# A decoder layer: Toeplitz gated mixing, cross-attention and top-two routed experts

A Trainium2 kernel in Tile, and a series of changes to it. Each change is traced through the code, then its result is given.

The kernel takes 800 tokens as seven row tiles `xs` and runs a gated tap mixing, a masked cross-attention per group of 100 tokens, and a feed-forward stage in which each token goes to two of eight experts. `route` scatters token rows into the DRAM buffer `xg`, and `rank_experts` sorts the experts by load into `order` and picks `plan`, the first entry of `PLANS` that holds the loads. A five-way `Switch` then runs `sparse` with that plan, or `dense` when no plan fits. In `sparse`, expert weights turn through twelve `wbuf` tiles, token rows and columns alternate in `rbuf` and `xbuf`, gates and token numbers use four entries of `gbuf` and `tbuf`, and `give` adds results into `z` by indirect DMA. PE follows code order under `manual_schedule`; elsewhere, dependencies recorded from each tile's accesses order writers and readers, and slots bound how far work runs ahead.

## The inputs

The reference program's inputs, by name, type and shape:

~~~text
x: float32 [8, 100, 512]
ctx_1024: float32 [8, 722, 512]
L0_attn_key: float32 [1024, 4, 512]
L0_attn_value: float32 [1024, 4, 512]
L0_attn_u_w: float32 [1024, 512]
L0_attn_u_b: float32 [1024]
L0_attn_v_w: float32 [1024, 512]
L0_attn_v_b: float32 [1024]
L0_attn_o_w: float32 [512, 1024]
L0_attn_o_b: float32 [512]
L0_attn_pos: float32 [8, 1023]
L0_attn_zero: float32 [8, 1]
L0_attn_neg: float32 [8, 1023]
L0_xattn_Wq: float32 [512, 512]
L0_xattn_bq: float32 [512]
L0_xattn_Wk: float32 [512, 512]
L0_xattn_bk: float32 [512]
L0_xattn_Wv: float32 [512, 512]
L0_xattn_bv: float32 [512]
L0_xattn_Wo: float32 [512, 512]
L0_xattn_bo: float32 [512]
L0_ffn_W1: float32 [8, 2048, 512]
L0_ffn_W2: float32 [8, 512, 2048]
L0_ffn_Wr: float32 [8, 512]
~~~

## The kernel

This version passes the check below.

~~~python
import math
from contextlib import ExitStack, contextmanager
import concourse.bass as bass
import concourse.tile as tile
from concourse import mybir
from concourse.masks import make_identity
from concourse._compat import with_exitstack
F32 = mybir.dt.float32
BF16 = mybir.dt.bfloat16
I32 = mybir.dt.int32
AF = mybir.ActivationFunctionType
ALU = mybir.AluOpType
AX = mybir.AxisListType
PE = mybir.EngineType.PE
ACT = mybir.EngineType.Activation
DVE = mybir.EngineType.DVE
POOL = mybir.EngineType.Pool
P = 128
NG = 8
LG = 100
T = NG * LG
HT = T // 2
NT = 7
LT = T - (NT - 1) * P
D = 512
DC = D // P
NH = 8
NHX = 16
DH = D // NHX
NE = 8
NQ = 4
NLAG = 2 * NG - 1
MASKED = -1.0e30
CAP = 256
SLOTS = NE * CAP
ST = CAP // P
NF = 16
PLANS = (
    (240, 240, 240, 240, 208, 192, 160, 128),
    (208,) * NE,
    (256, 256, 240, 224, 192, 176, 144, 128),
    (CAP,) * NE,
)
NP = len(PLANS)
FAR = 1.0e6
GATE = D
NUM = GATE + NE
RW = 528
@with_exitstack
def decoder_kernel(
    ctx: ExitStack,
    tc: tile.TileContext,
    x: bass.AP,
    ctxt: bass.AP,
    taps: bass.AP,
    uw: bass.AP,
    vw: bass.AP,
    ow: bass.AP,
    ub: bass.AP,
    vb: bass.AP,
    ob: bass.AP,
    wq: bass.AP,
    wk: bass.AP,
    wv: bass.AP,
    wo: bass.AP,
    bq: bass.AP,
    bk: bass.AP,
    bv: bass.AP,
    bo: bass.AP,
    w1: bass.AP,
    w2: bass.AP,
    wr: bass.AP,
    out: bass.AP,
):
    nc = tc.nc
    const = ctx.enter_context(tc.tile_pool(name="const", bufs=1))
    ring = ctx.enter_context(tc.tile_pool(name="ring", bufs=8))
    main = ctx.enter_context(tc.tile_pool(name="main", bufs=1))
    dram = ctx.enter_context(tc.tile_pool(name="dram", bufs=1, space=bass.MemoryType.DRAM))
    psum = {}
    @contextmanager
    def banks(name, ones, twos):
        with tc.tile_pool(name=f"ps1{name}", bufs=ones, space=bass.MemoryType.PSUM) as p1, \
                tc.tile_pool(name=f"ps2{name}", bufs=twos, space=bass.MemoryType.PSUM) as p2:
            psum[1], psum[2] = p1, p2
            yield
    def bank1(name):
        return psum[1].tile([P, D], F32, tag="b1", name=name)
    def bank2(name):
        return psum[2].tile([P, 2, D], F32, tag="b2", name=name)
    def weights(src, name):
        w = ring.tile([P, DC, D], F32, tag="w", name=name)
        nc.sync.dma_start(w, src)
        return w
    def cols(g):
        return slice(g * LG, (g + 1) * LG)
    def half(h):
        return slice(h * HT, (h + 1) * HT)
    def size(t):
        return P if t < NT - 1 else LT
    def toks(t):
        return slice(t * P, t * P + size(t))
    xrows = x.rearrange("g p d -> (g p) d")
    orows = out.rearrange("g p d -> (g p) d")
    idx = main.tile([P, 2, NT], I32, tag="idx", name="idx")
    order = main.tile([1, NE], I32, tag="order", name="order")
    plan = main.tile([1, 1], I32, tag="plan", name="plan")
    place = main.tile([P, NE, NE], F32, tag="place", name="place")
    front = ctx.enter_context(ExitStack())
    kvp = front.enter_context(tc.tile_pool(name="kvp", bufs=1))
    ctx_s = kvp.tile([P, DC, T], F32, tag="ctx_s", name="ctx_s")
    wk_s = ring.tile([P, DC, D], F32, tag="w", name="wk_s")
    nc.sync.dma_start(wk_s[:, 0, :], wk[:, 0, :])
    nc.sync.dma_start(ctx_s[:, 0, :], ctxt[:, 0, :])
    nc.sync.dma_start(wk_s[:, 1:, :], wk[:, 1:, :])
    nc.sync.dma_start(ctx_s[:, 1:, :], ctxt[:, 1:, :])
    xs = main.tile([P, NT, RW], F32, tag="xs", name="xs")
    for a, b in ((0, 4), (4, 6)):
        nc.sync.dma_start(
            xs[:, a:b, :D], xrows[a * P : b * P].rearrange("(t p) d -> p t d", p=P)
        )
    nc.sync.dma_start(xs[:LT, NT - 1, :D], xrows[toks(NT - 1)])
    ident = const.tile([P, P], F32, tag="ident", name="ident")
    make_identity(nc, ident)
    def small(shape, src, name, pool=const):
        t = pool.tile(shape, F32, tag=name, name=name)
        nc.gpsimd.dma_start(t, src)
        return t
    bk_s = small([P, DC], bk, "bk_s")
    vb_s = small([P, NH], vb, "vb_s")
    ub_s = small([P, NH], ub, "ub_s")
    taps_s = small([P, NH * NLAG], taps.rearrange("h k -> (h k)").partition_broadcast(P), "taps_s")
    ob_s = small([P, D], ob.partition_broadcast(P), "ob_s", kvp)
    bv_s = small([LG, D], bv.partition_broadcast(LG), "bv_s", kvp)
    bo_s = small([P, D], bo.partition_broadcast(P), "bo_s", kvp)
    bq_s = small([P, DC], bq, "bq_s")
    wr_s = small([P, DC, NE], wr, "wr_s")
    root = const.tile([P, 2, 4], F32, tag="root", name="root")
    nc.vector.memset(root[:, 0, :], 0.5)
    nc.vector.memset(root[:, 1, :], -0.5)
    eps_s = const.tile([P, 1], F32, tag="eps_s", name="eps_s")
    nc.vector.memset(eps_s, 1e-5)
    ones = const.tile([P, P], F32, tag="ones", name="ones")
    nc.vector.memset(ones, 1.0)
    ident_b = const.tile([LG, LG], BF16, tag="ident_b", name="ident_b")
    nc.vector.tensor_copy(ident_b, ident[:LG, :LG])
    mask = const.tile([LG, LG], BF16, tag="mask", name="mask")
    nc.gpsimd.memset(mask, 0.0)
    nc.gpsimd.affine_select(
        out=mask, in_=mask, compare_op=ALU.is_ge, fill=MASKED, base=0,
        pattern=[[-1, LG]], channel_multiplier=1,
    )
    mask4 = mask.unsqueeze(1).to_broadcast([LG, DC, LG])
    low = const.tile([P, NE, NE], F32, tag="low", name="low")
    nc.gpsimd.memset(low, 1.0)
    nc.gpsimd.affine_select(
        out=low, in_=low, compare_op=ALU.is_gt, fill=0.0, base=0,
        pattern=[[1, NE], [-1, NE]], channel_multiplier=0,
    )
    before = const.tile([P, P], F32, tag="before", name="before")
    nc.gpsimd.memset(before, 1.0)
    nc.gpsimd.affine_select(
        out=before, in_=before, compare_op=ALU.is_gt, fill=0.0, base=0,
        pattern=[[1, P]], channel_multiplier=-1,
    )
    first = const.tile([P, NE], F32, tag="first", name="first")
    cum = const.tile([P, NE], F32, tag="cum", name="cum")
    for e in range(NE):
        nc.vector.memset(first[:, e : e + 1], float(e * CAP))
    nc.vector.tensor_scalar_mul(cum, first, 1.0 / P)
    nums = const.tile([P, NE], F32, tag="nums", name="nums")
    room = const.tile([1, NP, NE], F32, tag="room", name="room")
    for e in range(NE):
        nc.vector.memset(nums[:, e : e + 1], float(e))
        for p in range(NP):
            nc.vector.memset(room[:, p, e : e + 1], float(PLANS[p][e]))
    limit = const.tile([P, NE], F32, tag="limit", name="limit")
    nc.vector.tensor_scalar_add(limit, first, float(CAP))
    number = const.tile([P, NT], I32, tag="number", name="number")
    nc.gpsimd.iota(number, pattern=[[P, NT]], base=0, channel_multiplier=1)
    nc.gpsimd.memset(xs[:, :, GATE:], 0.0)
    nc.gpsimd.tensor_copy(xs[:, :, NUM], number)
    xg = dram.tile([SLOTS, RW], F32, tag="xg", name="xg")
    z = dram.tile([T, D], F32, tag="z", name="z")
    empty = kvp.tile([P, RW], F32, tag="empty", name="empty")
    nc.vector.memset(empty, 0.0)
    nc.vector.memset(empty[:, NUM : NUM + 1], FAR)
    def to_columns(src, dst, t, name, copy):
        n = size(t)
        pt = bank1(name).rearrange("p (c t) -> p c t", c=DC)
        for c in range(DC):
            nc.tensor.transpose(pt[:, c, :n], src[:n, c * P : (c + 1) * P], ident[:n, :n])
        copy(dst[:, :, toks(t)], pt[:, :, :n])
    def norm(t, name, work, engine):
        n = size(t)
        row = xs[:n, t, :D]
        st = work.tile([P, 6], F32, tag="st", name=f"st_{name}_{t}")
        nc.vector.bn_stats(st[:n], row)
        mv = work.tile([P, 2], F32, tag="mv", name=f"mv_{name}_{t}")
        nc.vector.bn_aggr(mv[:n], st[:n])
        rs = work.tile([P, 1], F32, tag="rs", name=f"rs_{name}_{t}")
        nc.vector.tensor_scalar_add(rs[:n], mv[:n, 1:2], 1e-5)
        nc.gpsimd.tensor_tensor(rs[:n], rs[:n], root[:n, 1, :1], ALU.pow)
        engine.tensor_scalar(row, row, mv[:n, 0:1], rs[:n], ALU.subtract, ALU.mult)
    with front:
        vx = kvp.tile([LG, NG, D], F32, tag="vx", name="vx")
        kt = kvp.tile([P, DC, T], F32, tag="mid", name="kt")
        with tc.tile_pool(name="work_a", bufs=2) as work, banks("a", 4, 2):
            pk = [[bank1(f"pk_{o}_{t}") for t in range(2)] for o in range(2)]
            for o in range(2, DC):
                two = bank2(f"pk_{o}")
                pk.append([two[:, t, :] for t in range(2)])
            def key(o, c):
                for t in range(2):
                    nc.tensor.matmul(
                        pk[o][t][:, :HT], wk_s[:, c, o * P : (o + 1) * P], ctx_s[:, c, half(t)],
                        start=(c == 0), stop=(c == DC - 1),
                    )
            xt = main.tile([P, DC, T], F32, tag="xt", name="xt")
            ss = const.tile([P, NT], F32, tag="ss", name="ss")
            nc.vector.memset(ss, 1.0)
            xns = [work.tile([P, D], F32, tag="xn", name=f"xn_{t}", bufs=NT) for t in range(NT)]
            batches = (range(4), range(4, NT))
            def roots(tiles):
                s4 = ss[:, tiles[0] : tiles[-1] + 1]
                nc.vector.tensor_scalar_mul(s4, s4, 1.0 / D)
                nc.gpsimd.tensor_tensor(s4, s4, root[:, 0, : len(tiles)], ALU.pow)
                nc.vector.tensor_scalar_add(s4, s4, 1e-8)
                nc.vector.reciprocal(s4, s4)
            def scaled(tiles):
                for t in tiles:
                    n = size(t)
                    nc.vector.tensor_scalar_mul(xns[t][:n], xs[:n, t, :D], ss[:n, t : t + 1])
            def key_out(o, t, scalar):
                dst, src, bias = kt[:, o, half(t)], pk[o][t][:, :HT], bk_s[:, o : o + 1]
                if scalar:
                    nc.scalar.activation(dst, src, AF.Identity, bias=bias)
                else:
                    nc.vector.tensor_scalar_add(dst, src, bias)
            with tc.manual_schedule(engines={POOL}):
                with tc.manual_schedule(engines={PE, DVE, ACT}):
                    for o in range(DC):
                        key(o, 0)
                    for o in range(DC):
                        for c in range(1, DC):
                            key(o, c)
                        if o == 0:
                            key_out(0, 0, False)
                            key_out(0, 1, False)
                            for tiles in batches:
                                for t in tiles:
                                    n = size(t)
                                    nc.scalar.activation(
                                        xns[t][:n], xs[:n, t, :D], AF.Square, accum_out=ss[:n, t : t + 1]
                                    )
                        if o == 1:
                            key_out(1, 0, False)
                            key_out(1, 1, False)
                            roots(batches[0])
                            scaled(batches[0])
                            roots(batches[1])
                        if o == 2:
                            key_out(2, 0, False)
                            scaled(batches[1])
                            key_out(2, 1, True)
                    for t in range(NT):
                        if t == 2:
                            key_out(3, 0, False)
                            key_out(3, 1, True)
                        to_columns(xns[t], xt, t, f"xnt_{t}", nc.scalar.copy if t % 2 else nc.vector.tensor_copy)
                gt = kvp.tile([P, NH, T], F32, tag="big", name="gt")
                uws, vws = [], []
                for i in range(2):
                    vws.append(weights(vw[i], f"vw_{i}"))
                    uws.append(weights(uw[i], f"uw_{i}"))
                wv_s = weights(wv, "wv_s")
                ows = [weights(ow[i], f"ow_{i}") for i in range(2)]
                nc.sync.dma_start(
                    xg.rearrange("(p s) d -> p s d", p=P),
                    empty.unsqueeze(1).to_broadcast([P, SLOTS // P, RW]),
                )
                def features(w, b, h, name):
                    pf = bank2(f"p{name}_{h}")
                    for t in range(2):
                        for c in range(DC):
                            nc.tensor.matmul(
                                pf[:, t, :HT],
                                w[:, c, (h % 4) * P : (h % 4 + 1) * P],
                                xt[:, c, half(t)],
                                start=(c == 0),
                                stop=(c == DC - 1),
                            )
                    f = work.tile([P, T], F32, tag=name, name=f"{name}_{h}")
                    nc.scalar.activation(
                        f.rearrange("p (t n) -> p t n", t=2), pf[:, :, :HT], AF.Silu, bias=b[:, h : h + 1]
                    )
                    return f
                for h in range(NH):
                    v = features(vws[h // 4], vb_s, h, "v")
                    u = features(uws[h // 4], ub_s, h, "u")
                    y = work.tile([P, T], F32, tag="y", name=f"y_{h}")
                    def tap(k):
                        i = h * NLAG + k + NG - 1
                        return taps_s[:, i : i + 1]
                    nc.vector.tensor_scalar_mul(y, v, tap(0))
                    for k in range(1, NG):
                        n = T - k * LG
                        nc.vector.scalar_tensor_tensor(
                            y[:, k * LG :], v[:, :n], tap(k), y[:, k * LG :], ALU.mult, ALU.add
                        )
                        nc.vector.scalar_tensor_tensor(
                            y[:, :n], v[:, k * LG :], tap(-k), y[:, :n], ALU.mult, ALU.add
                        )
                    nc.gpsimd.tensor_tensor(gt[:, h, :], u, y, ALU.mult)
                    if h < NT:
                        row = xs[: size(h), h, :D]
                        nc.gpsimd.tensor_scalar_mul(row, row, 2.0)
                        nc.gpsimd.tensor_tensor(row, row, ob_s[: size(h)], ALU.add)
            for g in range(NG):
                pv = bank1(f"pv_{g}")
                for c in range(DC):
                    nc.tensor.matmul(
                        pv[:LG], ctx_s[:, c, cols(g)], wv_s[:, c, :], start=(c == 0), stop=(c == DC - 1)
                    )
                nc.vector.tensor_tensor(vx[:, g, :], pv[:LG], bv_s, ALU.add)
            wq_s = weights(wq, "wq_s")
            wo_s = weights(wo, "wo_s")
            x1t = main.tile([P, DC, T], F32, tag="xt", name="x1t")
            def mixed(t):
                n = size(t)
                po = bank1(f"po_{t}")
                for h in range(NH):
                    nc.tensor.matmul(
                        po[:n], gt[:, h, toks(t)], ows[h // 4][:, h % 4, :],
                        start=(h == 0), stop=(h == NH - 1),
                    )
                nc.vector.tensor_tensor(xs[:n, t, :D], po[:n], xs[:n, t, :D], ALU.add)
                norm(t, "a", work, nc.vector)
            def turned(t):
                n = size(t)
                to_columns(xs[:, t, :], x1t, t, f"x1t_{t}", nc.scalar.copy)
                nc.gpsimd.tensor_tensor(xs[:n, t, :D], xs[:n, t, :D], bo_s[:n], ALU.add)
            qa = kvp.tile([P, 2, DC, T], F32, tag="big", name="qa")
            qt, at = qa[:, 0], qa[:, 1]
            def queries(t):
                for o in range(DC):
                    pq = bank1(f"pq_{t}_{o}")
                    for c in range(DC):
                        nc.tensor.matmul(
                            pq[:, :HT], wq_s[:, c, o * P : (o + 1) * P], x1t[:, c, half(t)],
                            start=(c == 0), stop=(c == DC - 1),
                        )
                    nc.scalar.activation(
                        qt[:, o, half(t)], pq[:, :HT], AF.Identity, bias=bq_s[:, o : o + 1]
                    )
            with tc.manual_schedule(engines={PE}):
                for t in range(NT):
                    mixed(t)
                    if t > 0:
                        turned(t - 1)
                queries(0)
                turned(NT - 1)
                queries(1)
        with tc.tile_pool(name="work_b", bufs=2) as work, banks("b", 2, 3):
            scale = 1.0 / math.sqrt(DH)
            def weigh(g, i):
                if i == 0:
                    pr[g] = work.tile([LG, NHX, LG], F32, tag="pr", name=f"pr_{g}", bufs=3)
                sc = bank2(f"sc_{g}_{i}")
                for r2 in range(2):
                    nc.tensor.matmul(
                        sc[:LG, r2, :HT], ident_b, mask4, start=True, stop=False, skip_group_check=True,
                    )
                for c in range(DC):
                    for r2 in range(2):
                        r = 2 * i + r2
                        rows = slice(DH * r, DH * (r + 1))
                        nc.tensor.matmul(
                            sc[:LG, r2, cols(c)], qt[rows, c, cols(g)], kt[rows, c, cols(g)],
                            start=False, stop=True, skip_group_check=True,
                        )
                top = work.tile([LG, 2, DC], F32, tag="top", name=f"top_{g}_{i}", bufs=3)
                s4 = sc[:LG, :, :HT].rearrange("p r (c s) -> p r c s", c=DC)
                nc.vector.tensor_reduce(top, s4, AX.X, ALU.max)
                p8 = pr[g][:, 8 * i : 8 * i + 8, :]
                nc.vector.tensor_tensor(
                    p8.rearrange("p (r c) s -> p r c s", r=2), s4,
                    top.unsqueeze(3).to_broadcast([LG, 2, DC, LG]), ALU.subtract,
                )
                nc.scalar.activation(p8, p8, AF.Exp, scale=scale)
                sums = work.tile([LG, 8], F32, tag="sums", name=f"sums_{g}_{i}", bufs=3)
                nc.vector.tensor_reduce(sums, p8, AX.X, ALU.add)
                nc.vector.reciprocal(sums, sums)
                nc.gpsimd.tensor_tensor(
                    p8, p8, sums.unsqueeze(2).to_broadcast([LG, 8, LG]), ALU.mult
                )
            def turn(g, i):
                if i == 0:
                    prt[g] = work.tile([LG, NHX, LG], F32, tag="prt", name=f"prt_{g}", bufs=2)
                pt = bank2(f"pt_{g}_{i}")
                for k in range(8):
                    nc.tensor.transpose(
                        pt[:LG, k // 4, cols(k % 4)], pr[g][:, 8 * i + k, :], ident[:LG, :LG]
                    )
                nc.scalar.copy(
                    prt[g][:, 8 * i : 8 * i + 8, :].rearrange("p (r c) s -> p r (c s)", r=2),
                    pt[:LG, :, :HT],
                )
            def attend(g):
                av = bank1(f"av_{g}")
                for c in range(DC):
                    for r in range(4):
                        rows = slice(DH * r, DH * (r + 1))
                        nc.tensor.matmul(
                            av[rows, cols(c)],
                            vx[:, g, c * P + DH * r : c * P + DH * (r + 1)],
                            prt[g][:, 4 * r + c, :],
                            start=True, stop=True, skip_group_check=True,
                        )
                nc.scalar.copy(at[:, :, cols(g)], av[:, :HT].rearrange("p (c t) -> p c t", c=DC))
            x2t = main.tile([P, DC, T], F32, tag="xt", name="x2t")
            def project(t, engine):
                n = size(t)
                po = bank1(f"pw_{t}")
                for c in range(DC):
                    nc.tensor.matmul(
                        po[:n], at[:, c, toks(t)], wo_s[:, c, :], start=(c == 0), stop=(c == DC - 1)
                    )
                nc.vector.tensor_tensor(xs[:n, t, :D], po[:n], xs[:n, t, :D], ALU.add)
                norm(t, "b", work, engine)
            sel = work.tile([P, NT, NE], F32, tag="sel", name="sel", bufs=1)
            lgs = {}
            def logits(t, tiles):
                n = size(t)
                to_columns(xs[:, t, :], x2t, t, f"x2t_{t}", nc.scalar.copy)
                nc.scalar.dma_start(z[toks(t), :], xs[:n, t, :D])
                pl = bank1(f"pl_{t}")
                for c in range(DC):
                    nc.tensor.matmul(
                        pl[:n, :NE], x2t[:, c, toks(t)], wr_s[:, c, :], start=(c == 0), stop=(c == DC - 1)
                    )
                if t == tiles[0]:
                    lgs[tiles] = work.tile([P, len(tiles), NE], F32, tag="lg", name=f"lg_{t}")
                    if tiles[-1] == NT - 1:
                        nc.vector.memset(lgs[tiles], 0.0)
                nc.vector.tensor_copy(lgs[tiles][:n, t - tiles[0], :], pl[:n, :NE])
            def rank_experts(ends):
                shape = [P, NE, NE]
                load = work.tile([P, NE], F32, tag="load", name="load", bufs=1)
                nc.vector.tensor_tensor(load, ends, first, ALU.subtract)
                other = load.unsqueeze(1).to_broadcast(shape)
                own = load.unsqueeze(2).to_broadcast(shape)
                eq = work.tile(shape, F32, tag="eq", name="eq", bufs=1)
                nc.vector.tensor_tensor(eq, other, own, ALU.is_equal)
                nc.vector.tensor_tensor(eq, eq, low, ALU.mult)
                more = work.tile(shape, F32, tag="more", name="more", bufs=1)
                nc.vector.tensor_tensor(more, other, own, ALU.is_gt)
                nc.vector.tensor_tensor(more, more, eq, ALU.add)
                rank = work.tile([P, NE], F32, tag="rank", name="rank", bufs=1)
                nc.vector.tensor_reduce(rank, more, AX.X, ALU.add)
                nc.vector.tensor_tensor(
                    place, rank.unsqueeze(1).to_broadcast(shape),
                    nums.unsqueeze(2).to_broadcast(shape), ALU.is_equal,
                )
                one = [1, NE, NE]
                pick = work.tile(one, F32, tag="pick", name="pick", bufs=1)
                nc.vector.tensor_tensor(
                    pick, place[:1], nums[:1].unsqueeze(1).to_broadcast(one), ALU.mult
                )
                red = work.tile([1, NE], F32, tag="kth", name="kth", bufs=1)
                nc.vector.tensor_reduce(red, pick, AX.X, ALU.add)
                nc.vector.tensor_copy(order, red)
                nc.vector.tensor_tensor(
                    pick, place[:1], load[:1].unsqueeze(1).to_broadcast(one), ALU.mult
                )
                sorted_loads = work.tile([1, NE], F32, tag="sorted", name="sorted", bufs=1)
                nc.vector.tensor_reduce(sorted_loads, pick, AX.X, ALU.add)
                over = work.tile([1, NP, NE], F32, tag="over", name="over", bufs=1)
                nc.vector.tensor_tensor(
                    over, sorted_loads.unsqueeze(1).to_broadcast([1, NP, NE]), room, ALU.is_gt
                )
                full = work.tile([1, NP], F32, tag="full", name="full", bufs=1)
                nc.vector.tensor_reduce(full, over, AX.X, ALU.max)
                nc.vector.scalar_tensor_tensor(full, full, float(NP), nums[:1, :NP], ALU.mult, ALU.add)
                nc.vector.tensor_scalar(full, full, float(NP), None, ALU.min)
                best = work.tile([1, 1], F32, tag="best", name="best", bufs=1)
                nc.vector.tensor_reduce(best, full, AX.X, ALU.min)
                nc.vector.tensor_copy(plan, best)
            def route(tiles):
                m, a = len(tiles), tiles[0]
                lg = lgs[tiles]
                name = f"{a}"
                def over_experts(t):
                    return t.unsqueeze(2).to_broadcast([P, m, NE])
                def over_tiles(t, k=m):
                    return t.unsqueeze(1).to_broadcast([t.shape[0], k, NE])
                red = work.tile([P, m], F32, tag="red", name=f"red_{name}")
                ex = work.tile([P, m, NE], F32, tag="ex", name=f"ex_{name}")
                nc.vector.tensor_reduce(red, lg, AX.X, ALU.max)
                nc.vector.tensor_tensor(ex, lg, over_experts(red), ALU.subtract)
                nc.scalar.activation(ex, ex, AF.Exp)
                rk = work.tile([P, m, NE, NE], F32, tag="rk", name=f"rk_{name}", bufs=1)
                tie = work.tile([P, m, NE, NE], F32, tag="tie", name=f"tie_{name}", bufs=1)
                other = lg.unsqueeze(2).to_broadcast([P, m, NE, NE])
                own = lg.unsqueeze(3).to_broadcast([P, m, NE, NE])
                nc.vector.tensor_tensor(tie, other, own, ALU.is_equal)
                nc.vector.tensor_tensor(
                    tie.rearrange("p g e f -> p g (e f)"),
                    tie.rearrange("p g e f -> p g (e f)"),
                    low.rearrange("p e f -> p (e f)").unsqueeze(1).to_broadcast([P, m, NE * NE]),
                    ALU.mult,
                )
                nc.vector.tensor_tensor(rk, other, own, ALU.is_gt)
                nc.vector.tensor_tensor(rk, rk, tie, ALU.add)
                s = sel[:, a : a + m, :]
                nc.vector.tensor_reduce(s, rk, AX.X, ALU.add)
                nc.vector.tensor_scalar(s, s, 2.0, None, ALU.is_lt)
                pc = bank1(f"pc_{name}")
                whole = m if tiles[-1] < NT - 1 else m - 1
                def count(lhs, rhs, i, j, first_one):
                    nc.tensor.matmul(
                        pc[:, i * NE : j * NE], lhs, rhs, start=first_one, stop=True, skip_group_check=True
                    )
                count(ones, over_tiles(cum), 0, m, True)
                count(before, s[:, :whole, :], 0, whole, False)
                if whole < m:
                    count(before[:LT], s[:LT, whole, :], whole, m, False)
                for i in range(m - 1):
                    count(ones, over_tiles(s[:, i, :], m - 1 - i), i + 1, m, False)
                nc.vector.tensor_tensor(ex, ex, s, ALU.mult)
                nc.vector.tensor_reduce(red, ex, AX.X, ALU.add)
                nc.vector.reciprocal(red, red)
                nc.vector.tensor_tensor(
                    xs[:, a : a + m, GATE : GATE + NE], ex, over_experts(red), ALU.mult
                )
                slot = work.tile([P, m, NE], F32, tag="slot", name=f"slot_{name}")
                lohi = work.tile([P, 2, m], F32, tag="lohi", name=f"lohi_{name}")
                pcs = pc[:, : m * NE].rearrange("p (g e) -> p g e", g=m)
                nc.vector.tensor_tensor(slot, pcs, over_tiles(limit), ALU.is_ge)
                nc.vector.scalar_tensor_tensor(slot, slot, FAR, pcs, ALU.mult, ALU.add)
                nc.vector.tensor_tensor(slot, slot, s, ALU.mult)
                nc.vector.tensor_reduce(lohi[:, 0, :], slot, AX.X, ALU.add)
                nc.vector.tensor_reduce(lohi[:, 1, :], slot, AX.X, ALU.max)
                nc.vector.tensor_tensor(lohi[:, 0, :], lohi[:, 0, :], lohi[:, 1, :], ALU.subtract)
                nc.vector.tensor_copy(idx[:, :, a : a + m], lohi)
                for t in tiles:
                    n = size(t)
                    for k in range(2):
                        i = nc.gpsimd.indirect_dma_start(
                            out=xg,
                            out_offset=bass.IndirectOffsetOnAxis(ap=idx[:n, k, t : t + 1], axis=0),
                            in_=xs[:n, t, :],
                            in_offset=None,
                            bounds_check=SLOTS - 1,
                            oob_is_err=False,
                        )
                        for j in put:
                            tc.declare_no_dep(i.ins, j, reason="no slot is used twice")
                        put.append(i.ins)
                for i in range(whole):
                    nc.vector.tensor_tensor(cum, cum, s[:, i, :], ALU.add)
                if whole < m:
                    pn = bank1("pn")
                    nc.tensor.matmul(pn[:, :NE], ones, cum, start=True, stop=False)
                    nc.tensor.matmul(pn[:, :NE], ones[:LT], s[:LT, whole, :], start=False, stop=True)
                    rank_experts(pn[:, :NE])
            pr, prt, put = {}, {}, []
            ready = {g: [t for t in range(NT) if min(NG - 1, (t * P + size(t) - 1) // LG) == g] for g in range(NG)}
            first_tiles, next_tiles, last_tiles = (0, 1, 2), (3, 4), (5, 6)
            routed = {t: b for b in (first_tiles, next_tiles, last_tiles) for t in b}
            with tc.manual_schedule(engines={PE}):
                for g in range(2):
                    weigh(g, 0)
                    weigh(g, 1)
                for g in range(NG + 1):
                    if g < NG:
                        turn(g, 0)
                        turn(g, 1)
                    if g + 2 < NG:
                        weigh(g + 2, 0)
                    if g > 0:
                        for t in ready[g - 1]:
                            project(t, nc.vector if t >= 4 else nc.gpsimd)
                    if g + 2 < NG:
                        weigh(g + 2, 1)
                    if g > 1:
                        for t in ready[g - 2]:
                            logits(t, routed[t])
                    if g < NG:
                        attend(g)
                    if g == 6:
                        route(first_tiles)
                route(next_tiles)
                for t in last_tiles:
                    logits(t, last_tiles)
                with tc.manual_schedule(engines={DVE}):
                    route(last_tiles)
    both = (mybir.EngineType.SP, POOL)
    _, nth_expert = nc.values_load_multi_w_load_instructions(
        order[:1, :], engines=both, min_val=0, max_val=NE - 1
    )
    taken = nc.values_load(plan[:1, :1], min_val=0, max_val=NP)
    work = ctx.enter_context(tc.tile_pool(name="work_d", bufs=2))
    ring2 = ctx.enter_context(tc.tile_pool(name="ring2", bufs=4))
    wbuf = [
        (ring if i < 8 else ring2).tile([P, DC, D], F32, tag="w", name=f"wbuf_{i}")
        for i in range(3 * NQ)
    ]
    rbuf = [work.tile([P, ST, RW], F32, tag="rows", name=f"rows_{i}") for i in range(2)]
    xbuf = [work.tile([P, DC, CAP], F32, tag="xe", name=f"xe_{i}") for i in range(2)]
    gbuf = [work.tile([P, ST], F32, tag="gs", name=f"gs_{i}", bufs=4) for i in range(4)]
    tbuf = [work.tile([P, ST], I32, tag="to", name=f"to_{i}", bufs=4) for i in range(4)]
    g8 = work.tile([P, ST, NE], F32, tag="g8", name="g8", bufs=1)
    nth = [0]
    def expert_weights(src, k):
        ws = []
        for q in range(NQ):
            w = wbuf[nth[0] % len(wbuf)]
            nth[0] += 1
            nc.sync.dma_start(w, src[bass.ds(nth_expert[k], 1), q].rearrange("e p c d -> p (e c) d"))
            ws.append(w)
        return ws
    def fetch(k):
        rows = rbuf[k % 2]
        nc.gpsimd.dma_start(
            rows,
            xg.rearrange("(e s p) d -> e s p d", e=NE, p=P)[bass.ds(nth_expert[k], 1)]
            .rearrange("e s p d -> p (e s) d"),
        )
    def expert_tokens(k):
        rows, gs, to = rbuf[k % 2], gbuf[k % 4], tbuf[k % 4]
        nc.vector.tensor_tensor(
            g8, rows[:, :, GATE : GATE + NE],
            place[:, k, :].unsqueeze(1).to_broadcast([P, ST, NE]), ALU.mult,
        )
        nc.vector.tensor_reduce(gs, g8, AX.X, ALU.add)
        nc.vector.tensor_copy(to, rows[:, :, NUM])
    def expert_columns(k, ps):
        rows, xe = rbuf[k % 2], xbuf[k % 2]
        for s in range(ST):
            pt = ps.tile([P, DC, P], F32, tag="ph", name=f"xe_{k}_{s}")
            for c in range(DC):
                nc.tensor.transpose(pt[:, c, :], rows[:, s, c * P : (c + 1) * P], ident)
            nc.vector.tensor_copy(xe[:, :, s * P : (s + 1) * P], pt)
        expert_tokens(k)
    for k in range(2):
        fetch(k)
    firsts, seconds = {0: expert_weights(w1, 0)}, {0: expert_weights(w2, 0)}
    firsts[1] = expert_weights(w1, 1)
    def sparse(widths):
        nth[0] = 3 * NQ
        inner = ExitStack()
        ps = inner.enter_context(tc.tile_pool(name="ps_d", bufs=4, space=bass.MemoryType.PSUM))
        tmp = inner.enter_context(tc.tile_pool(name="work_f", bufs=2))
        def hidden(k, w):
            n = widths[k]
            ht = tmp.tile([P, NF, CAP], F32, tag="ht", name=f"ht_{k}", bufs=1)
            for f2 in range(NF // 2):
                ph = ps.tile([P, 2, CAP], F32, tag="ph", name=f"ph_{k}_{f2}")
                for i in range(2):
                    q, f = divmod(2 * f2 + i, DC)
                    for c in range(DC):
                        nc.tensor.matmul(
                            ph[:, i, :n], w[q][:, c, f * P : (f + 1) * P], xbuf[k % 2][:, c, :n],
                            start=(c == 0), stop=(c == DC - 1),
                        )
                nc.scalar.activation(ht[:, 2 * f2 : 2 * f2 + 2, :n], ph[:, :, :n], AF.Silu)
            return ht
        def give(k, s, rows):
            gs, to = gbuf[k % 4], tbuf[k % 4]
            ys = tmp.tile([P, D], F32, tag="ys", name=f"ys_{k}_{s}")
            nc.vector.tensor_scalar_mul(ys, rows, gs[:, s : s + 1])
            nc.gpsimd.indirect_dma_start(
                out=z,
                out_offset=bass.IndirectOffsetOnAxis(ap=to[:, s : s + 1], axis=0),
                in_=ys,
                in_offset=None,
                bounds_check=T - 1,
                oob_is_err=False,
                compute_op=ALU.add,
            )
        def outputs(k, w, ht):
            n = widths[k]
            if n % P == 0:
                for s in range(n // P):
                    py = ps.tile([P, D], F32, tag="py", name=f"py_{k}_{s}")
                    for f in range(NF):
                        nc.tensor.matmul(
                            py, ht[:, f, s * P : (s + 1) * P], w[f // DC][:, f % DC, :],
                            start=(f == 0), stop=(f == NF - 1),
                        )
                    give(k, s, py)
                return None
            py = [ps.tile([P, D], F32, tag="py", name=f"py_{k}_{o}") for o in range(DC)]
            def add(f, o):
                nc.tensor.matmul(
                    py[o][:, :n], w[f // DC][:, f % DC, o * P : (o + 1) * P], ht[:, f, :n],
                    start=(f == 0), stop=(f == NF - 1),
                )
            for f in range(NF - DC):
                for o in range(DC):
                    add(f, o)
            yt = tmp.tile([P, DC, CAP], F32, tag="yt", name=f"yt_{k}")
            if n < CAP:
                nc.gpsimd.memset(yt[:, :, n:], 0.0)
            for o in range(DC):
                for f in range(NF - DC, NF):
                    add(f, o)
                nc.vector.tensor_copy(yt[:, o, :n], py[o][:, :n])
            return yt
        def turned_outputs(k, yt):
            for s in range((widths[k] + P - 1) // P):
                pr = ps.tile([P, D], F32, tag="ph", name=f"pr_{k}_{s}")
                for c in range(DC):
                    nc.tensor.transpose(
                        pr[:, c * P : (c + 1) * P], yt[:, c, s * P : (s + 1) * P], ident
                    )
                give(k, s, pr)
        yts = {}
        with tc.manual_schedule(engines={PE}):
            expert_columns(0, ps)
            expert_columns(1, ps)
            for k in range(NE):
                if k > 0:
                    seconds[k] = expert_weights(w2, k)
                    if k + 1 < NE:
                        firsts[k + 1] = expert_weights(w1, k + 1)
                if k + 1 < NE and k > 0:
                    fetch(k + 1)
                ht = hidden(k, firsts[k])
                if k + 1 < NE and k > 0:
                    expert_columns(k + 1, ps)
                if k > 0 and yts[k - 1] is not None:
                    turned_outputs(k - 1, yts[k - 1])
                yts[k] = outputs(k, seconds[k], ht)
            if yts[NE - 1] is not None:
                turned_outputs(NE - 1, yts[NE - 1])
        for t in range(NT):
            n = size(t)
            zl = tmp.tile([P, D], F32, tag="zl", name=f"zl_{t}", bufs=NT)
            (nc.scalar if t % 2 else nc.sync).dma_start(zl[:n], z[toks(t), :])
            st = tmp.tile([P, 6], F32, tag="st", name=f"st_d_{t}", bufs=3)
            nc.vector.bn_stats(st[:n], zl[:n])
            mv = tmp.tile([P, 2], F32, tag="mv", name=f"mv_d_{t}", bufs=3)
            nc.vector.bn_aggr(mv[:n], st[:n])
            rs = tmp.tile([P, 1], F32, tag="rs", name=f"rs_d_{t}", bufs=3)
            nc.vector.tensor_scalar_add(rs[:n], mv[:n, 1:2], 1e-5)
            nc.gpsimd.tensor_tensor(rs[:n], rs[:n], root[:n, 1, :1], ALU.pow)
            mu = tmp.tile([P, 1], F32, tag="mu", name=f"mu_d_{t}", bufs=3)
            nc.vector.tensor_scalar(mu[:n], mv[:n, 0:1], rs[:n], -1.0, ALU.mult, ALU.mult)
            nc.scalar.activation(zl[:n], zl[:n], AF.Identity, bias=mu[:n], scale=rs[:n])
            (nc.scalar if t % 2 else nc.sync).dma_start(orows[toks(t), :], zl[:n])
        inner.close()
    def dense():
        inner = ExitStack()
        work = inner.enter_context(tc.tile_pool(name="work_e", bufs=2))
        inner.enter_context(banks("e", 4, 2))
        nth[0] = 0
        def again(src):
            w = wbuf[nth[0] % (2 * NQ)]
            nth[0] += 1
            nc.sync.dma_start(w, src)
            return w
        acc = work.tile([P, DC, T], F32, tag="acc", name="acc", bufs=1)
        nc.gpsimd.tensor_copy(acc, x2t)
        selc = work.tile([NE, NE, P], F32, tag="sel", name="sel", bufs=1)
        nc.vector.tensor_copy(selc, ident[:NE, :NE].unsqueeze(2).to_broadcast([NE, NE, P]))
        pg = bank2("pg")
        for t in range(NT):
            n = size(t)
            nc.tensor.transpose(
                pg[:NE, t // 4, t % 4 * P : t % 4 * P + n], xs[:n, t, GATE : GATE + NE], ident[:n, :n]
            )
        gtr = work.tile([NE, T], F32, tag="gtr", name="gtr", bufs=1)
        nc.vector.tensor_copy(gtr[:, :D], pg[:NE, 0, :])
        nc.vector.tensor_copy(gtr[:, D:], pg[:NE, 1, : T - D])
        pairs = wbuf[2 * NQ :]
        def gates(e):
            return pairs[e // 2].rearrange("p c d -> p (c d)")[:, e % 2 * T : (e % 2 + 1) * T]
        for e in range(NE):
            pb = bank2(f"pb_{e}")
            for t in range(2):
                nc.tensor.matmul(pb[:, t, :HT], selc[:, e, :], gtr[:, half(t)], start=True, stop=True)
            copy = nc.scalar.copy if e % 2 else nc.vector.tensor_copy
            copy(gates(e).rearrange("p (t n) -> p t n", t=2), pb[:, :, :HT])
        def hidden(e, q, t, w):
            ht = work.tile([P, DC, HT], F32, tag="ht", name=f"ht_{e}_{q}_{t}", bufs=3)
            for f2 in range(2):
                ph = bank2(f"ph_{e}_{q}_{t}_{f2}")
                for i in range(2):
                    f = 2 * f2 + i
                    for c in range(DC):
                        nc.tensor.matmul(
                            ph[:, i, :HT], w[:, c, f * P : (f + 1) * P], x2t[:, c, half(t)],
                            start=(c == 0), stop=(c == DC - 1),
                        )
                hh = ht[:, 2 * f2 : 2 * f2 + 2, :]
                nc.scalar.activation(hh, ph[:, :, :HT], AF.Silu)
                nc.vector.tensor_tensor(
                    hh, hh, gates(e)[:, half(t)].unsqueeze(1).to_broadcast([P, 2, HT]), ALU.mult
                )
            return ht
        def contribute(e, q, t, w, ht):
            for o in range(DC):
                py = bank1(f"py_{e}_{q}_{t}_{o}")
                for f in range(DC):
                    nc.tensor.matmul(
                        py[:, :HT], w[:, f, o * P : (o + 1) * P], ht[:, f, :],
                        start=(f == 0), stop=(f == DC - 1),
                    )
                nc.vector.tensor_tensor(acc[:, o, half(t)], py[:, :HT], acc[:, o, half(t)], ALU.add)
        pending = None
        for e in range(NE):
            for q in range(NQ):
                w1_s = again(w1[e, q])
                w2_s = again(w2[e, q])
                for t in range(2):
                    ht = hidden(e, q, t, w1_s)
                    if pending is not None:
                        contribute(*pending)
                    pending = (e, q, t, w2_s, ht)
        contribute(*pending)
        for t in range(NT):
            n = size(t)
            pz = bank1(f"pz_{t}")
            for c in range(DC):
                nc.tensor.transpose(pz[:n, c * P : (c + 1) * P], acc[:, c, toks(t)], ident)
            st = work.tile([P, 6], F32, tag="st", name=f"st_c_{t}")
            nc.vector.bn_stats(st[:n], pz[:n])
            mv = work.tile([P, 2], F32, tag="mv", name=f"mv_c_{t}")
            nc.vector.bn_aggr(mv[:n], st[:n])
            rs = work.tile([P, 1], F32, tag="rs", name=f"rs_c_{t}")
            nc.scalar.activation(rs[:n], mv[:n, 1:2], AF.Sqrt, bias=eps_s[:n])
            nc.vector.reciprocal(rs[:n], rs[:n])
            zr = work.tile([P, D], F32, tag="zr", name=f"zr_{t}", bufs=3)
            nc.vector.tensor_scalar(zr[:n], pz[:n], mv[:n, 0:1], rs[:n], ALU.subtract, ALU.mult)
            nc.sync.dma_start(orows[toks(t), :], zr[:n])
        inner.close()
    for arm in tc.Switch(taken, n=NP + 1):
        if arm < NP:
            sparse(PLANS[arm])
        else:
            dense()
def _layout(np, inputs):
    a = {k: np.asarray(v) for k, v in inputs.items()}
    def columns(m):
        return m.reshape(m.shape[0], DC, P).transpose(2, 1, 0)
    def features(w):
        return w.reshape(2, D, DC, P).transpose(0, 3, 2, 1)
    return [
        ("x", a["x"]),
        ("ctxt", columns(a["ctx_1024"][:, :LG].reshape(T, D))),
        ("taps", np.concatenate(
            [a["L0_attn_neg"][:, : NG - 1][:, ::-1], a["L0_attn_zero"], a["L0_attn_pos"][:, : NG - 1]], axis=1
        )),
        ("uw", features(a["L0_attn_u_w"])),
        ("vw", features(a["L0_attn_v_w"])),
        ("ow", a["L0_attn_o_w"].reshape(D, 2, DC, P).transpose(1, 3, 2, 0)),
        ("ub", a["L0_attn_u_b"].reshape(NH, P).T),
        ("vb", a["L0_attn_v_b"].reshape(NH, P).T),
        ("ob", a["L0_attn_o_b"]),
        ("wq", columns(a["L0_xattn_Wq"])),
        ("wk", columns(a["L0_xattn_Wk"])),
        ("wv", columns(a["L0_xattn_Wv"])),
        ("wo", columns(a["L0_xattn_Wo"])),
        ("bq", a["L0_xattn_bq"].reshape(DC, P).T),
        ("bk", a["L0_xattn_bk"].reshape(DC, P).T),
        ("bv", a["L0_xattn_bv"]),
        ("bo", a["L0_xattn_bo"]),
        ("w1", a["L0_ffn_W1"].reshape(NE, NQ, D, DC, P).transpose(0, 1, 4, 3, 2)),
        ("w2", a["L0_ffn_W2"].reshape(NE, D, NQ, DC, P).transpose(0, 2, 4, 3, 1)),
        ("wr", columns(a["L0_ffn_Wr"])),
    ]
def kernel(**inputs):
    import numpy as _np
    import concourse.bacc as _bacc
    import concourse.tile as _tile
    from concourse import mybir as _mybir
    from concourse.bass_utils import run_bass_kernel_spmd as _run
    nc = _bacc.Bacc("TRN2", target_bir_lowering=False, num_devices=1)
    arrays, args = {}, []
    for name, value in _layout(_np, inputs):
        value = _np.ascontiguousarray(value)
        arrays[f"in_{name}_dram"] = value
        args.append(
            nc.dram_tensor(
                f"in_{name}_dram", value.shape, _mybir.dt.from_np(value.dtype), kind="ExternalInput"
            ).ap()
        )
    args.append(nc.dram_tensor("out_0_dram", (NG, LG, D), F32, kind="ExternalOutput").ap())
    with _tile.TileContext(nc) as tc:
        decoder_kernel(tc, *args)
    r = _run(nc, [arrays], core_ids=[0])
    return r.results[0]["out_0_dram"]
~~~

## The check

Each version is built for the chip and then run in the instruction-level simulator with its race detector on. The run must end, and the outputs must be finite and agree with the reference within bounds. A version can fail by a data race (a PSUM bank conflict among them), a semaphore race, a deadlock, NaN or inf, wrong values, a read of memory that it has not written, or a refusal by the build. The simulator fills memory that was never written with NaN and refuses most reads of bytes that still belong to an earlier tile. Tile gives a tile its slot at its first write; tiles of one tag take their slots in the order in which the code first writes them, while other ready work may be reordered; a deadlock over slots is found when the kernel is built.

## Change 1, to the kernel above

~~~diff
--- before.py
+++ after.py
@@ -774,7 +774,7 @@
         gtr = work.tile([NE, T], F32, tag="gtr", name="gtr", bufs=1)
         nc.vector.tensor_copy(gtr[:, :D], pg[:NE, 0, :])
         nc.vector.tensor_copy(gtr[:, D:], pg[:NE, 1, : T - D])
-        pairs = wbuf[2 * NQ :]
+        pairs = [ring2.tile([P, DC, D], F32, tag="w", name=f"gates_{i}") for i in range(NE // 2)]
         def gates(e):
             return pairs[e // 2].rearrange("p c d -> p (c d)")[:, e % 2 * T : (e % 2 + 1) * T]
         for e in range(NE):
@@ -812,8 +812,8 @@
         pending = None
         for e in range(NE):
             for q in range(NQ):
-                w1_s = again(w1[e, q])
-                w2_s = again(w2[e, q])
+                w1_s = weights(w1[e, q], f"w1_{e}_{q}")
+                w2_s = weights(w2[e, q], f"w2_{e}_{q}")
                 for t in range(2):
                     ht = hidden(e, q, t, w1_s)
                     if pending is not None:
~~~

In `dense`, the gates move from `wbuf[2 * NQ :]` to four new `ring2` tiles, and the expert weights move from the rotated `wbuf` tiles of `again` to new `ring` tiles made by `weights`. Two things are to be checked: whether every `wbuf` slot is released, its prefetch landed, before a new tile's first write, and whether eight `ring` slots cover the weights that `pending` keeps live.

`wbuf` is twelve tiles: eight from `ring` (bufs=8) and four from `ring2` (bufs=4). Ahead of the `Switch`, `expert_weights(w1, 0)`, `expert_weights(w2, 0)` and `expert_weights(w1, 1)` write entries 0–3, 4–7 and 8–11, so every slot of both pools is taken. The readers are matmuls in `hidden` and `outputs` inside arms 0 to 3. A release waits for all accessors of its tile, and an arm is a unit that outside instructions cannot enter. The accessors of these tiles stand ahead of the `Switch` and inside arms 0 to 3, so the release stands after the whole `Switch`, whichever arm is taken.

Arm 4 thus starts with zero free slots. `w1_0_0` needs a `ring` slot, the slot needs the `Switch` to end, and the end needs `hidden`, which reads `w1_0_0`. `gates_0` waits on `ring2` in the same way; `pb_0` and `pb_1` stay uncopied in both `b2` slots, and `pb_2` cannot start.

`pending` keeps one older `w2_s` beside the current pair, three tiles against eight slots. That count fits, but no slot is ever granted.

Verdict: it deadlocks.

Result: the version deadlocked.

~~~text
DeadlockException: Deadlock detected!
Tile w1_0_0_8231 (needed by I-8232, InstDMACopy from kernel.py::93) is waiting for a slot of tag 'w' of pool 'ring' (bufs=8); all of that tag's slots are held by wbuf_0_2055, wbuf_1_2056, wbuf_2_2057, wbuf_3_2058, wbuf_4_2059, wbuf_5_2060, wbuf_6_2061, wbuf_7_2062.
Tile gates_0_8195 (needed by I-8202, InstTensorCopy from kernel.py::785) is waiting for a slot of tag 'w' of pool 'ring2' (bufs=4); all of that tag's slots are held by wbuf_10_2065, wbuf_11_2066, wbuf_8_2063, wbuf_9_2064.
Tile pb_2_8207 (needed by I-8208, InstMatmult from kernel.py::783) is waiting for a slot of tag 'b2' of pool 'ps2e' (bufs=2); all of that tag's slots are held by pb_0_8199, pb_1_8203.
If the tiles on a line above must be live at the same time, raise bufs= for their tag or give some of them another tag.
[cut]
~~~

## Change 2, to the kernel above

~~~diff
--- before.py
+++ after.py
@@ -718,8 +718,6 @@
                 give(k, s, pr)
         yts = {}
         with tc.manual_schedule(engines={PE}):
-            expert_columns(0, ps)
-            expert_columns(1, ps)
             for k in range(NE):
                 if k > 0:
                     seconds[k] = expert_weights(w2, k)
~~~

The calls `expert_columns(0, ps)` and `expert_columns(1, ps)` are deleted from the start of the PE schedule in `sparse`, and the loop over `k` is left as printed. Two things are to be checked: whether `xbuf[0]` and `xbuf[1]` hold their experts' transposed tokens before `hidden` reads them, and whether `gbuf` and `tbuf` entries 0 and 1 are written before `give` reads them.

`xbuf[0]` and `xbuf[1]` are written only by the `tensor_copy` in `expert_columns`. Its remaining call stands under `if k + 1 < NE and k > 0:`, so it serves experts 2 to 7: `xbuf[0]` is first written in iteration 1 and `xbuf[1]` in iteration 2. The first PE work of a sparse arm is `hidden(0, firsts[0])`, which reads `xbuf[0][:, c, :n]`. One arm runs, so no other arm has filled it. `work_d` opens after `with front:` has closed `kvp`, so `xe_0` lies where tiles such as `ctx_s` were, and without a write those bytes still belong to the earlier tile. The first matmul's read is refused.

`gbuf` and `tbuf` are filled by `expert_tokens`, called only from `expert_columns`, so entries 0 and 1 are first written for experts 4 and 5. `give` for expert 0 runs in iteration 0 or 1 and would read entry 0 of each unwritten. This second fault comes after `hidden` for expert 0. A chip would compute on stale bytes as if they were expert 0's tokens.

Verdict: it reads memory that it has not written, or goes out of bounds.

Result: the version read memory that it had not written, or went out of bounds.

~~~text
RuntimeError: Attempt to read data for sbuf tensor xe_0_2069 (id: 221) accessed memory that's potentially conflicting with
  - ctx_s_73 (line 111, id: 10)
~~~

## Change 3, to the kernel above

~~~diff
--- before.py
+++ after.py
@@ -593,8 +593,7 @@
                 route(next_tiles)
                 for t in last_tiles:
                     logits(t, last_tiles)
-                with tc.manual_schedule(engines={DVE}):
-                    route(last_tiles)
+                route(last_tiles)
     both = (mybir.EngineType.SP, POOL)
     _, nth_expert = nc.values_load_multi_w_load_instructions(
         order[:1, :], engines=both, min_val=0, max_val=NE - 1
@@ -621,32 +620,33 @@
             ws.append(w)
         return ws
     def fetch(k):
-        rows = rbuf[k % 2]
+        rows, gs, to = rbuf[k % 2], gbuf[k % 4], tbuf[k % 4]
         nc.gpsimd.dma_start(
             rows,
             xg.rearrange("(e s p) d -> e s p d", e=NE, p=P)[bass.ds(nth_expert[k], 1)]
             .rearrange("e s p d -> p (e s) d"),
         )
-    def expert_tokens(k):
-        rows, gs, to = rbuf[k % 2], gbuf[k % 4], tbuf[k % 4]
         nc.vector.tensor_tensor(
             g8, rows[:, :, GATE : GATE + NE],
             place[:, k, :].unsqueeze(1).to_broadcast([P, ST, NE]), ALU.mult,
         )
         nc.vector.tensor_reduce(gs, g8, AX.X, ALU.add)
         nc.vector.tensor_copy(to, rows[:, :, NUM])
-    def expert_columns(k, ps):
-        rows, xe = rbuf[k % 2], xbuf[k % 2]
+        return rows, gs, to
+    def expert_columns(k, rows, ps):
+        xe = xbuf[k % 2]
         for s in range(ST):
             pt = ps.tile([P, DC, P], F32, tag="ph", name=f"xe_{k}_{s}")
             for c in range(DC):
                 nc.tensor.transpose(pt[:, c, :], rows[:, s, c * P : (c + 1) * P], ident)
             nc.vector.tensor_copy(xe[:, :, s * P : (s + 1) * P], pt)
-        expert_tokens(k)
-    for k in range(2):
-        fetch(k)
+        return xe
+    fetched = {k: fetch(k) for k in range(2)}
     firsts, seconds = {0: expert_weights(w1, 0)}, {0: expert_weights(w2, 0)}
     firsts[1] = expert_weights(w1, 1)
+    with tc.tile_pool(name="ps_x", bufs=2, space=bass.MemoryType.PSUM) as ps, \
+            tc.manual_schedule(engines={PE}):
+        xes = {k: expert_columns(k, fetched[k][0], ps) for k in range(2)}
     def sparse(widths):
         nth[0] = 3 * NQ
         inner = ExitStack()
@@ -661,7 +661,7 @@
                     q, f = divmod(2 * f2 + i, DC)
                     for c in range(DC):
                         nc.tensor.matmul(
-                            ph[:, i, :n], w[q][:, c, f * P : (f + 1) * P], xbuf[k % 2][:, c, :n],
+                            ph[:, i, :n], w[q][:, c, f * P : (f + 1) * P], xes[k][:, c, :n],
                             start=(c == 0), stop=(c == DC - 1),
                         )
                 nc.scalar.activation(ht[:, 2 * f2 : 2 * f2 + 2, :n], ph[:, :, :n], AF.Silu)
@@ -718,18 +718,16 @@
                 give(k, s, pr)
         yts = {}
         with tc.manual_schedule(engines={PE}):
-            expert_columns(0, ps)
-            expert_columns(1, ps)
             for k in range(NE):
                 if k > 0:
                     seconds[k] = expert_weights(w2, k)
                     if k + 1 < NE:
                         firsts[k + 1] = expert_weights(w1, k + 1)
                 if k + 1 < NE and k > 0:
-                    fetch(k + 1)
+                    fetched[k + 1] = fetch(k + 1)
                 ht = hidden(k, firsts[k])
                 if k + 1 < NE and k > 0:
-                    expert_columns(k + 1, ps)
+                    xes[k + 1] = expert_columns(k + 1, fetched[k + 1][0], ps)
                 if k > 0 and yts[k - 1] is not None:
                     turned_outputs(k - 1, yts[k - 1])
                 yts[k] = outputs(k, seconds[k], ht)
~~~

The body of `expert_tokens` moves into `fetch`, the first two `expert_columns` calls move ahead of the `Switch` into pool `ps_x`, and `route(last_tiles)` loses its DVE manual schedule. Two things are to be checked: whether `xes[0]` and `xes[1]` stay valid in every arm that reads them, and whether each `fetch` writes `rbuf`, `gbuf` and `tbuf` only after their earlier readers finish.

Ahead of the `Switch`, `expert_columns` fills `xbuf[0]` and `xbuf[1]` through `ps_x`: four one-bank tiles over two slots, each freed by its `tensor_copy`. The pool closes before `ps_d` takes four `ph` and four `py` banks, the eight that the Trainium skill's PSUM page gives. The loop sets only keys 2 to 7 of `xes`. One arm runs, so each sparse arm enters with experts 0 and 1 in place, and the copy for expert 2 into `xbuf[0]` waits for the matmuls of `hidden(0, ...)`. `dense` reads neither buffer.

In iteration k, `fetch(k + 1)` reuses the `rbuf` entry of expert k − 1, whose transposes and `g8` and `to` reads stand earlier in the code; the DMA waits for them. Its `gs` and `to` were expert k − 3's, last read by `give` no later than iteration k − 2. Experts k − 1, k and k + 1 use three of four entries.

`route(last_tiles)` keeps its data dependencies. Its SBUF slots are held only by earlier `route` calls, and its two `b1` slots by `x2t_6` and `pl_6`, which `logits` copies out; none of these needs anything from it.

Verdict: it passes the check.

Result: the version passed the check.

## Change 4, to the kernel above

~~~diff
--- before.py
+++ after.py
@@ -593,8 +593,7 @@
                 route(next_tiles)
                 for t in last_tiles:
                     logits(t, last_tiles)
-                with tc.manual_schedule(engines={DVE}):
-                    route(last_tiles)
+                route(last_tiles)
     both = (mybir.EngineType.SP, POOL)
     _, nth_expert = nc.values_load_multi_w_load_instructions(
         order[:1, :], engines=both, min_val=0, max_val=NE - 1
~~~

The DVE manual schedule around `route(last_tiles)` is removed, so that call runs under the enclosing PE manual schedule alone. Two things are to be checked: whether the slots of the tiles that `route` and `rank_experts` allocate can be granted without a cycle in any permitted DVE order, and whether `order`, `plan` and `place` are complete, from the final `cum`, before their readers run.

In `route`, tags `rk` and `tie` have one slot, and `red`, `ex`, `slot` and `lohi` have two. Each tag is first written in code order over the three calls, so `tie_5` waits for `tie_3`, `rk_5` for `rk_3`, and `ex_5` for `ex_0` or `ex_3`. Every holder belongs to an earlier call, and no instruction of an earlier call reads a tile of a later one. The waits point backwards only, whatever DVE order is chosen. `rank_experts` runs once, with one tile in each of its ten `bufs=1` tags. In PSUM, `pc_5` and `pn` follow `x2t_6` and `pl_6` through two `b1` slots, both freed by copies that route's own inputs need.

For tiles 5 and 6 `whole` is 1, so `cum` gains tile 5, and the second matmul into `pn` adds tile 6 from `s[:LT, whole, :]`, 32 rows. The first matmul into `pn` reads `cum` after the add, `load` reads `pn`, and `place`, `order` and `plan` descend from `load`. The register loads and `expert_tokens` depend on those writes. These edges come from tile accesses, which the diff leaves alone.

Verdict: it passes the check.

Result: the version passed the check.
